# A change to a kernel

A Trainium2 kernel in Tile for eight cores. Each change is traced through the code before it is run; then its result is given, and at the end why.

## The reference

~~~python
import numpy as np
import jax
import jax.numpy as jnp
def _softmax(x, axis=-1):
    return jax.nn.softmax(x, axis=axis)
def _gelu(x):
    return jax.nn.gelu(x, approximate=True)
def _silu(x):
    return jax.nn.silu(x)
def _sigmoid(x):
    return jax.nn.sigmoid(x)
def _layernorm(x, axis=-1, eps=1e-05):
    m = jnp.mean(x, axis=axis, keepdims=True)
    v = jnp.var(x, axis=axis, keepdims=True)
    return (x - m) / jnp.sqrt(v + eps)
def _scatter_add(tgt, idx, src, axis=0):
    return tgt.at[idx].add(src)
def _segment_sum(src, seg, n):
    return jax.ops.segment_sum(src, seg, n)
kernel_name = 'mk_cond_seq_d1_seqx_r4_b30a02'
def setup_float32(seed: int=0):
    np.random.seed(seed)
    _w = jnp.asarray
    def _rec_inputs():
        import jax
        import jax.numpy as jnp
        _rk = jax.random.key(0)
        x = 7.22e-05 + 1 * jax.random.normal(jax.random.fold_in(_rk, 1), (2, 1024, 256), jnp.float32)
        _lenS = 1024 - jax.random.randint(jax.random.fold_in(_rk, 7), (2,), 0, max(1, 1024 // 4) + 1, jnp.int32)
        _lenS2 = 1024 - jax.random.randint(jax.random.fold_in(_rk, 8), (2,), 0, max(1, 1024 // 4) + 1, jnp.int32)
        cond_1024 = 0.0061147 + 1.02565 * jax.random.normal(jax.random.fold_in(_rk, 11), (2, 256), jnp.float32)
        return (x, cond_1024)
    x, cond_1024 = _rec_inputs()
    def _L0_cond_setup():
        import jax, jax.numpy as jnp
        import numpy as np
        DIM = 256
        MLP_RATIO = 4
        EPS = 1e-06
        def rmsnorm(x, w):
            return x * jax.lax.rsqrt(jnp.mean(x * x, axis=-1, keepdims=True) + EPS) * w
        def film(x, cond, w, b):
            ss = cond @ w + b
            scale, shift = jnp.split(ss, 2, axis=-1)
            return x * (1.0 + scale[:, None, :]) + shift[:, None, :]
        key = jax.random.key(0)
        ks = jax.random.split(key, 16)
        B, N, D = (4, 512, DIM)
        H = D * MLP_RATIO
        s = lambda fan_in: 1.0 / np.sqrt(fan_in)
        return {'x': jax.random.normal(ks[0], (B, N, D), jnp.float32), 'cond': jax.random.normal(ks[1], (B, D), jnp.float32), 'norm1_w': jnp.ones((D,), jnp.float32), 'film1_w': jax.random.normal(ks[2], (D, 2 * D), jnp.float32) * s(D), 'film1_b': jnp.zeros((2 * D,), jnp.float32), 'q_w': jax.random.normal(ks[3], (D, D), jnp.float32) * s(D), 'q_b': jnp.zeros((D,), jnp.float32), 'k_w': jax.random.normal(ks[4], (D, D), jnp.float32) * s(D), 'k_b': jnp.zeros((D,), jnp.float32), 'v_w': jax.random.normal(ks[5], (D, D), jnp.float32) * s(D), 'v_b': jnp.zeros((D,), jnp.float32), 'proj_w': jax.random.normal(ks[6], (D, D), jnp.float32) * s(D), 'proj_b': jnp.zeros((D,), jnp.float32), 'norm2_w': jnp.ones((D,), jnp.float32), 'film2_w': jax.random.normal(ks[7], (D, 2 * D), jnp.float32) * s(D), 'film2_b': jnp.zeros((2 * D,), jnp.float32), 'mlp_w1': jax.random.normal(ks[8], (D, H), jnp.float32) * s(D), 'mlp_b1': jnp.zeros((H,), jnp.float32), 'mlp_w2': jax.random.normal(ks[9], (H, D), jnp.float32) * s(H), 'mlp_b2': jnp.zeros((D,), jnp.float32)}
    _L0_cond_all = _L0_cond_setup()
    _L0_cond_in = {k: v for k, v in _L0_cond_all.items() if k in ('norm1_w', 'film1_w', 'film1_b', 'q_w', 'q_b', 'k_w', 'k_b', 'v_w', 'v_b', 'proj_w', 'proj_b', 'norm2_w', 'film2_w', 'film2_b', 'mlp_w1', 'mlp_b1', 'mlp_w2', 'mlp_b2')}
    del _L0_cond_all
    return {'x': x, 'cond_1024': cond_1024, 'L0_cond_norm1_w': _L0_cond_in['norm1_w'], 'L0_cond_film1_w': _L0_cond_in['film1_w'], 'L0_cond_film1_b': _L0_cond_in['film1_b'], 'L0_cond_q_w': _L0_cond_in['q_w'], 'L0_cond_q_b': _L0_cond_in['q_b'], 'L0_cond_k_w': _L0_cond_in['k_w'], 'L0_cond_k_b': _L0_cond_in['k_b'], 'L0_cond_v_w': _L0_cond_in['v_w'], 'L0_cond_v_b': _L0_cond_in['v_b'], 'L0_cond_proj_w': _L0_cond_in['proj_w'], 'L0_cond_proj_b': _L0_cond_in['proj_b'], 'L0_cond_norm2_w': _L0_cond_in['norm2_w'], 'L0_cond_film2_w': _L0_cond_in['film2_w'], 'L0_cond_film2_b': _L0_cond_in['film2_b'], 'L0_cond_mlp_w1': _L0_cond_in['mlp_w1'], 'L0_cond_mlp_b1': _L0_cond_in['mlp_b1'], 'L0_cond_mlp_w2': _L0_cond_in['mlp_w2'], 'L0_cond_mlp_b2': _L0_cond_in['mlp_b2']}
def reference_float32(x, cond_1024, L0_cond_norm1_w, L0_cond_film1_w, L0_cond_film1_b, L0_cond_q_w, L0_cond_q_b, L0_cond_k_w, L0_cond_k_b, L0_cond_v_w, L0_cond_v_b, L0_cond_proj_w, L0_cond_proj_b, L0_cond_norm2_w, L0_cond_film2_w, L0_cond_film2_b, L0_cond_mlp_w1, L0_cond_mlp_b1, L0_cond_mlp_w2, L0_cond_mlp_b2):
    import jax
    import jax.numpy as jnp
    def _L0_cond_ref(x, cond, norm1_w, film1_w, film1_b, q_w, q_b, k_w, k_b, v_w, v_b, proj_w, proj_b, norm2_w, film2_w, film2_b, mlp_w1, mlp_b1, mlp_w2, mlp_b2):
        import jax, jax.numpy as jnp
        import numpy as np
        DIM = 256
        MLP_RATIO = 4
        EPS = 1e-06
        def rmsnorm(x, w):
            return x * jax.lax.rsqrt(jnp.mean(x * x, axis=-1, keepdims=True) + EPS) * w
        def film(x, cond, w, b):
            ss = cond @ w + b
            scale, shift = jnp.split(ss, 2, axis=-1)
            return x * (1.0 + scale[:, None, :]) + shift[:, None, :]
        B, N, D = x.shape
        x_in = x
        h = film(rmsnorm(x, norm1_w), cond, film1_w, film1_b)
        Q = h @ q_w + q_b
        K = h @ k_w + k_b
        V = h @ v_w + v_b
        scores = jnp.einsum('bnd,bmd->bnm', Q, K) * D ** (-0.5)
        attn = jax.nn.softmax(scores, axis=-1)
        out = jnp.einsum('bnm,bmd->bnd', attn, V)
        x = x_in + (out @ proj_w + proj_b)
        x_in = x
        h = film(rmsnorm(x, norm2_w), cond, film2_w, film2_b)
        h = jax.nn.gelu(h @ mlp_w1 + mlp_b1, approximate=False) @ mlp_w2 + mlp_b2
        return x_in + h
    x = _L0_cond_ref(x, cond_1024, L0_cond_norm1_w, L0_cond_film1_w, L0_cond_film1_b, L0_cond_q_w, L0_cond_q_b, L0_cond_k_w, L0_cond_k_b, L0_cond_v_w, L0_cond_v_b, L0_cond_proj_w, L0_cond_proj_b, L0_cond_norm2_w, L0_cond_film2_w, L0_cond_film2_b, L0_cond_mlp_w1, L0_cond_mlp_b1, L0_cond_mlp_w2, L0_cond_mlp_b2)
    return x
_drawn_inputs = setup_float32
def setup_float32(seed=0):
    import zlib
    import numpy as np
    out = dict(_drawn_inputs(seed))
    spreads = {'L0_cond_norm1_w': (1.0, 0.2),
     'L0_cond_film1_b': (0.0, 0.1),
     'L0_cond_q_b': (0.0, 0.1),
     'L0_cond_k_b': (0.0, 0.1),
     'L0_cond_v_b': (0.0, 0.1),
     'L0_cond_proj_b': (0.0, 0.1),
     'L0_cond_norm2_w': (1.0, 0.2),
     'L0_cond_film2_b': (0.0, 0.1),
     'L0_cond_mlp_b1': (0.0, 0.1),
     'L0_cond_mlp_b2': (0.0, 0.1)}
    factors = {}
    for name, (base, spread) in spreads.items():
        noise = np.random.default_rng([zlib.crc32(name.encode()), seed]).standard_normal(out[name].shape)
        drawn = base * np.exp(spread * noise) if base else spread * noise
        out[name] = jnp.asarray(drawn.astype(out[name].dtype))
    for name, factor in factors.items():
        out[name] = (out[name] * factor).astype(out[name].dtype)
    return out
def setup_inputs():
    return {k: jnp.asarray(v).astype(jnp.bfloat16) for k, v in setup_float32(0).items()}
def reference(**inputs):
    out = reference_float32(**{k: v.astype(jnp.float32) for k, v in inputs.items()})
    return jax.tree.map(lambda v: v.astype(jnp.bfloat16), out)
~~~

## The kernel

This version passes the check below.

~~~python
from concourse import bass, mybir
from concourse.libnrt import (
    PhysicalAddress,
    get_dma_mask_from_physical,
    logical_to_physical_core_id,
)
from concourse.masks import make_identity
F32 = mybir.dt.float32
BF16 = mybir.dt.bfloat16
ACT = mybir.ActivationFunctionType
ALU = mybir.AluOpType
AX = mybir.AxisListType
ENG = mybir.EngineType
PRE = "L0_cond_"
def input_shard_spec():
    return {"x": ("core_a", None, None), "cond_1024": ("core_a", None)}
def kernel(tc, ins, outs):
    nc = tc.nc
    out = outs[0]
    x = ins["x"]
    w = {k[len(PRE):]: v for k, v in ins.items() if k.startswith(PRE)}
    cond = ins["cond_1024"]
    with (
        tc.sbuf_pool(name="const", bufs=1) as cp,
        tc.sbuf_pool(name="junk", bufs=6) as jp,
        tc.psum_pool(name="pss", bufs=3) as pss,
        tc.psum_pool(name="psu", bufs=2) as psu,
        tc.psum_pool(name="psm", bufs=3) as psm,
        tc.manual_schedule(),
    ):
        every = cp.tile([128, 2, 7, 256], BF16, name="every")
        groups = [list(range(8))]
        condr = cp.tile([2, 128], BF16, name="condr")
        vecA = cp.tile([6, 128], BF16, name="vecA")
        qbr = cp.tile([4, 128], BF16, name="qbr")
        vecB = cp.tile([14, 128], BF16, name="vecB")
        rowb = cp.tile([128, 2, 256], BF16, name="rowb")
        xr = cp.tile([128, 8, 256], BF16, name="xr")
        own = xr
        wt = {}
        for name, cols in (("q_w", 256), ("k_w", 256), ("v_w", 256), ("proj_w", 256),
                           ("film1_w", 512), ("film2_w", 512), ("mlp_w1", 1024)):
            wt[name] = cp.tile([128, 2, cols], BF16, name=name)
        w2 = cp.tile([128, 8, 256], BF16, name="w2")
        def rows(ap, n):
            return ap[:].rearrange("(r c) -> r c", r=n)
        def wload(eng, name):
            eng.dma_start(out=wt[name][:], in_=w[name][:, :].rearrange("(k p) c -> p k c", p=128))
        wload(nc.scalar, "q_w")
        wload(nc.scalar, "k_w")
        nc.scalar.dma_start(out=condr[:], in_=cond[0, :].rearrange("(r c) -> r c", r=2))
        def film1(eng, half):
            eng.dma_start(out=wt["film1_w"][:, :, half * 256:(half + 1) * 256],
                          in_=w["film1_w"][:, half * 256:(half + 1) * 256].rearrange("(k p) c -> p k c", p=128))
        film1(nc.scalar, 0)
        nc.scalar.preload_act_table_set("natural_log_exp_and_others")
        pid = nc.sync.partition_id()
        for c in range(4):
            nc.sync.dma_start(
                out=xr[:, 2 * c:2 * c + 2, :],
                in_=x[0, bass.ds(((pid + c) % 4) * 256, 256), :].rearrange("(p t) d -> p t d", t=2),
            )
            if c == 1:
                film1(nc.sync, 1)
        wload(nc.sync, "v_w")
        wload(nc.sync, "proj_w")
        wload(nc.sync, "film2_w")
        wload(nc.sync, "mlp_w1")
        nc.sync.dma_start(out=w2[:], in_=w["mlp_w2"][:, :].rearrange("(k p) c -> p k c", p=128))
        wz = cp.tile([128, 512], BF16, name="wz")
        nc.vector.memset(wz[:], 0.0)
        ident = cp.tile([128, 128], BF16, name="ident")
        make_identity(nc, ident[:])
        onec = cp.tile([128, 1], BF16, name="onec")
        nc.vector.memset(onec[:], 1.0)
        epsb = cp.tile([128, 1], F32, name="epsb")
        nc.vector.memset(epsb[:], 1e-6)
        nc.gpsimd.dma_start(out=vecA[2:6, :], in_=rows(w["film1_b"], 4))
        nc.gpsimd.dma_start(out=vecA[0:2, :], in_=rows(w["norm1_w"], 2))
        nc.gpsimd.dma_start(out=qbr[0:2, :], in_=rows(w["q_b"], 2))
        nc.gpsimd.dma_start(out=qbr[2:4, :], in_=rows(w["v_b"], 2))
        def filler(pool, tag):
            p = pool.tile([128, 512], F32, name="wp", tag=tag)
            def fill(n, cols=128):
                for _ in range(n):
                    nc.tensor.matmul(p[:, :cols], lhsT=wz[:, :128], rhs=wz[:, :cols], start=True, stop=True)
            return fill
        with tc.collective(replica_groups=groups, shared_outs=[every[:]], sems=8) as cc:
            nc.gpsimd.dma_start(out=vecB[0:2, :], in_=rows(w["norm2_w"], 2))
            nc.gpsimd.dma_start(out=vecB[2:6, :], in_=rows(w["film2_b"], 4))
            nc.gpsimd.dma_start(out=vecB[6:14, :], in_=rows(w["mlp_b1"], 8))
            nc.gpsimd.dma_start(out=rowb[:, 0, :], in_=w["proj_b"][:].partition_broadcast(128))
            nc.gpsimd.dma_start(out=rowb[:, 1, :], in_=w["mlp_b2"][:].partition_broadcast(128))
            mhalf = cp.tile([128, 1], F32, name="mhalf")
            nc.gpsimd.memset(mhalf[:], -0.5)
            def transpose(dst_ps, src):
                nc.tensor.transpose(dst_ps, src, ident[: src.shape[0], : src.shape[0]])
            def columns(src, n, name):
                p = psm.tile([128, n], BF16, name="colp", tag="m")
                transpose(p[:], src[:])
                c = cp.tile([128, n], F32, name=name)
                nc.vector.tensor_copy(c[:], p[:])
                return c
            def wT(name, engine, pool=psm, tag="m"):
                p = pool.tile([128, 2, 256], BF16, name="wtp", tag=tag)
                for k in range(2):
                    for j in range(2):
                        transpose(p[:, k, j * 128:(j + 1) * 128], wt[name][:, j, k * 128:(k + 1) * 128])
                t = cp.tile([128, 2, 256], BF16, name=name + "T")
                engine(t[:], p[:])
                return t
            def merge(l, r, p, d):
                for j in range(2):
                    nc.tensor.matmul(p, lhsT=l[:, j, d * 128:(d + 1) * 128], rhs=r[:, j, :],
                                     start=(j == 0), stop=(j == 1))
            def film_mm(fw, condc, fps=None, cols=range(4)):
                if fps is None:
                    fps = psm.tile([128, 4], F32, name="fps", tag="m")
                for c in cols:
                    for k in range(2):
                        nc.tensor.matmul(fps[:, c:c + 1], lhsT=fw[:, k, c * 128:(c + 1) * 128],
                                         rhs=condc[:, k:k + 1], start=(k == 0), stop=(k == 1))
                return fps
            def film(fps, bias, nw, tag):
                ss = cp.tile([128, 4], F32, name="fss" + tag)
                nc.vector.tensor_tensor(out=ss[:], in0=fps, in1=bias, op=ALU.add)
                a = cp.tile([128, 2], F32, name="a" + tag)
                nc.vector.scalar_tensor_tensor(out=a[:], in0=ss[:, 0:2], scalar=1.0, in1=nw,
                                               op0=ALU.add, op1=ALU.mult)
                return a, ss[:, 2:4]
            def matvec(lhs, rhs):
                p = psm.tile([128, 2], F32, name="cps", tag="m")
                for m in range(2):
                    for k in range(2):
                        nc.tensor.matmul(p[:, m:m + 1], lhsT=lhs[:, k, m * 128:(m + 1) * 128],
                                         rhs=rhs[:, k:k + 1], start=(k == 0), stop=(k == 1))
                return p
            def sumsq_dve(dst, src, start=0.0):
                j = jp.tile([128, 256], BF16, name="jd", tag="jd")
                nc.vector.tensor_tensor_reduce(out=j[:], in0=src, in1=src, scale=1.0, scalar=start,
                                               op0=ALU.mult, op1=ALU.add, accum_out=dst)
            def sumsq_act(dst, src):
                j = jp.tile([128, 256], BF16, name="ja", tag="ja")
                nc.scalar.activation(out=j[:], in_=src, func=ACT.Square, accum_out=dst)
            def ln_ms(dst, ss):
                nc.scalar.activation(out=dst, in_=ss, func=ACT.Ln, scale=1.0 / 256, bias=epsb[:])
            def rstd_act(dst, lnv, ss):
                ln_ms(lnv, ss)
                nc.scalar.activation(out=dst, in_=lnv, func=ACT.Exp, scale=-0.5)
            xT = cp.tile([128, 2, 8, 128], BF16, name="xT")
            xn = cp.tile([128, 8, 256], BF16, name="xn")
            ssq = cp.tile([128, 8], F32, name="ssq")
            lnv = cp.tile([128, 8], F32, name="lnv")
            rr = cp.tile([128, 8], F32, name="rr")
            def scale_dve(t):
                nc.vector.tensor_scalar(xn[:, t, :], xr[:, t, :], rr[:, t:t + 1], None, op0=ALU.mult)
            def scale_act(t):
                nc.scalar.activation(out=xn[:, t, :], in_=xr[:, t, :], func=ACT.Copy, scale=rr[:, t:t + 1])
            def rstd_keys(c):
                rstd_act(rr[:, 2 * c:2 * c + 2], lnv[:, 2 * c:2 * c + 2], ssq[:, 2 * c:2 * c + 2])
            def xtrans_mm(c):
                p = psm.tile([128, 2, 2, 128], BF16, name="xtp", tag="m")
                for t in range(2):
                    for d in range(2):
                        transpose(p[:, d, t, :], xn[:, 2 * c + t, d * 128:(d + 1) * 128])
                return p
            def xtrans(c, copy):
                p = xtrans_mm(c)
                copy(xT[:, :, 2 * c:2 * c + 2, :], p[:])
            fill = filler(psu, "u")
            fill(4, 512)
            fill(3)
            wqT = wT("q_w", nc.vector.tensor_copy)
            sumsq_act(ssq[:, 0:1], xr[:, 0, :])
            sumsq_dve(ssq[:, 1:2], xr[:, 1, :])
            rstd_keys(0)
            cps = psm.tile([128, 2], BF16, name="condp", tag="m")
            transpose(cps[:], condr[:])
            condc = cp.tile([128, 2], BF16, name="condc")
            nc.vector.tensor_copy(condc[:], cps[:])
            p_wkT = psm.tile([128, 2, 256], BF16, name="wtp", tag="m")
            for k in range(2):
                for j in range(2):
                    transpose(p_wkT[:, k, j * 128:(j + 1) * 128], wt["k_w"][:, j, k * 128:(k + 1) * 128])
            vcA = columns(vecA, 6, "vcA")
            wkT = cp.tile([128, 2, 256], BF16, name="k_wT")
            nc.vector.tensor_copy(wkT[:], p_wkT[:])
            fill(5)
            gp = [pss.tile([128, 256], F32, name="gps", tag="s") for d in range(2)]
            fps1 = film_mm(wt["film1_w"], condc, cols=(0, 1))
            merge(wqT, wkT, gp[0][:], 0)
            ssa = cp.tile([128, 2], F32, name="ssa")
            nc.vector.tensor_tensor(out=ssa[:], in0=fps1[:, 0:2], in1=vcA[:, 2:4], op=ALU.add)
            a1 = cp.tile([128, 2], F32, name="a1")
            nc.vector.scalar_tensor_tensor(out=a1[:], in0=ssa[:], scalar=1.0, in1=vcA[:, 0:2],
                                           op0=ALU.add, op1=ALU.mult)
            fps1s = psm.tile([128, 4], F32, name="fps", tag="m")
            film_mm(wt["film1_w"], condc, fps1s, (2, 3))
            merge(wqT, wkT, gp[1][:], 1)
            qbc_ps = psm.tile([128, 4], BF16, name="qbp", tag="m")
            transpose(qbc_ps[:], qbr[:])
            sumsq_act(ssq[:, 2:3], xr[:, 2, :])
            for t in range(2):
                scale_dve(t)
            G = cp.tile([128, 2, 256], BF16, name="G")
            nc.scalar.activation(out=G[:, 0, :], in_=gp[0][:], func=ACT.Copy, scale=a1[:, 0:1])
            s1 = cp.tile([128, 2], F32, name="s1")
            nc.vector.tensor_tensor(out=s1[:], in0=fps1s[:, 2:4], in1=vcA[:, 4:6], op=ALU.add)
            s1b = cp.tile([128, 2], BF16, name="s1b")
            nc.vector.tensor_copy(s1b[:], s1[:])
            qbc = cp.tile([128, 4], F32, name="qbc")
            nc.vector.tensor_copy(qbc[:], qbc_ps[:])
            nc.vector.tensor_scalar(G[:, 1, :], gp[1][:], a1[:, 1:2], None, op0=ALU.mult)
            sumsq_act(ssq[:, 3:4], xr[:, 3, :])
            rstd_keys(1)
            p_x0 = xtrans_mm(0)
            cqp = matvec(wt["q_w"], s1b)
            nc.vector.tensor_copy(xT[:, :, 0:2, :], p_x0[:])
            cq = cp.tile([128, 2], BF16, name="cq")
            nc.vector.tensor_tensor(out=cq[:], in0=cqp[:], in1=qbc[:, 0:2], op=ALU.add)
            a1s = cp.tile([128, 2], F32, name="a1s")
            nc.vector.tensor_scalar(a1s[:], a1[:], 1.0 / 16, None, op0=ALU.mult)
            fill(2)
            p_wvT = psu.tile([128, 2, 256], BF16, name="wtp", tag="u")
            for k in range(2):
                for j in range(2):
                    transpose(p_wvT[:, k, j * 128:(j + 1) * 128], wt["v_w"][:, j, k * 128:(k + 1) * 128])
            PT = cp.tile([128, 2, 256], BF16, name="PT")
            pps = []
            for e in range(2):
                p = pss.tile([128, 256], F32, name="ptp", tag="s")
                for d in range(2):
                    nc.tensor.matmul(p[:], lhsT=G[:, d, e * 128:(e + 1) * 128], rhs=xT[:, d, 0:2, :],
                                     start=(d == 0), stop=(d == 1))
                pps.append(p)
                if e == 0:
                    gk = matvec(wkT, cq)
            cvp = matvec(wt["v_w"], s1b)
            for t in (5, 7):
                sumsq_act(ssq[:, t:t + 1], xr[:, t, :])
            wvT = cp.tile([128, 2, 256], BF16, name="v_wT")
            nc.scalar.activation(out=wvT[:], in_=p_wvT[:], func=ACT.Copy)
            nc.gpsimd.tensor_scalar(xn[:, 3, :], xr[:, 3, :], rr[:, 3:4], None, op0=ALU.mult)
            scale_dve(2)
            sumsq_dve(ssq[:, 6:7], xr[:, 6, :])
            sumsq_dve(ssq[:, 4:5], xr[:, 4, :])
            gcol = cp.tile([128, 2], F32, name="gcol")
            nc.vector.tensor_tensor(out=gcol[:], in0=gk[:], in1=a1s[:], op=ALU.mult)
            cv = cp.tile([128, 2], F32, name="cv")
            nc.vector.tensor_tensor(out=cv[:], in0=cvp[:], in1=qbc[:, 2:4], op=ALU.add)
            cvb = cp.tile([128, 2, 128], BF16, name="cvb")
            nc.gpsimd.tensor_copy(cvb[:], cv[:].unsqueeze(2).to_broadcast([128, 2, 128]))
            nc.scalar.activation(out=PT[:, 0, :], in_=pps[0][:], func=ACT.Identity,
                                 scale=a1s[:, 0:1], bias=gcol[:, 0:1])
            nc.vector.tensor_scalar(PT[:, 1, :], pps[1][:], a1s[:, 1:2], gcol[:, 1:2],
                                    op0=ALU.mult, op1=ALU.add)
            xtrans(1, nc.vector.tensor_copy)
            small = psm.tile([128, 20], F32, name="small", tag="m")
            film_mm(wt["film2_w"], condc, small[:, 16:20])
            nc.tensor.matmul(small[:, 0:14], lhsT=vecB[:], rhs=ident[:14, :14], start=True, stop=True)
            wvpp = psu.tile([128, 2, 256], F32, name="wvpp", tag="u")
            for d in range(2):
                merge(wvT, wt["proj_w"], wvpp[:, d, :], d)
            cyp = psm.tile([128, 256], F32, name="cyp", tag="m")
            for k in range(2):
                nc.tensor.matmul(cyp[:], lhsT=cvb[:, k, :], rhs=wt["proj_w"][:, k, :], start=(k == 0), stop=(k == 1))
            rstd_act(rr[:, 4:8], lnv[:, 4:8], ssq[:, 4:8])
            xres = cp.tile([128, 2, 256], F32, name="xres")
            cyb = cp.tile([128, 256], F32, name="cyb")
            AT = cp.tile([128, 2, 8, 128], BF16, name="AT")
            def score_tile():
                return pss.tile([128, 4, 128], F32, name="sp", tag="s")
            def scores(p, t, h, js=range(4)):
                for j in js:
                    for e in range(2):
                        nc.tensor.matmul(p[:, j, :], lhsT=xT[:, e, 4 * h + j, :], rhs=PT[:, e, t * 128:(t + 1) * 128],
                                         start=(j == 0 and e == 0), stop=(e == 1), skip_group_check=True)
            def exps(p, t, h):
                nc.scalar.activation(out=AT[:, t, 4 * h:4 * h + 4, :], in_=p[:], func=ACT.Exp)
            ups = [None, None]
            def values(t, h, js=None):
                if h == 0:
                    ups[t] = psu.tile([128, 256], F32, name="ups", tag="u")
                p = ups[t]
                for j in js or range(4 * h, 4 * h + 4):
                    for e in range(2):
                        nc.tensor.matmul(p[:, e * 128:(e + 1) * 128], lhsT=xn[:, j, e * 128:(e + 1) * 128], rhs=AT[:, t, j, :],
                                         start=(j == 0 and e == 0), stop=(j == 7), skip_group_check=True)
            def row_sums(t):
                for j in range(8):
                    nc.tensor.matmul(lps[:, t:t + 1], lhsT=AT[:, t, j, :], rhs=onec[:],
                                     start=(t == 0 and j == 0), stop=(j == 7), skip_group_check=True)
            s00 = score_tile()
            scores(s00, 0, 0)
            scale_dve(4)
            scale_act(5)
            scale_dve(6)
            scale_dve(7)
            vcB = cp.tile([128, 20], F32, name="vcB")
            nc.vector.tensor_copy(vcB[:, 0:14], small[:, 0:14])
            nc.vector.tensor_copy(vcB[:, 16:20], small[:, 16:20])
            cyc = cp.tile([128, 256], F32, name="cyc")
            nc.scalar.activation(out=cyc[:], in_=cyp[:], func=ACT.Copy)
            exps(s00, 0, 0)
            nc.gpsimd.tensor_tensor(out=cyb[:], in0=cyc[:], in1=rowb[:, 0, :], op=ALU.add)
            for t in range(2):
                nc.gpsimd.tensor_tensor(out=xres[:, t, :], in0=own[:, t, :], in1=cyb[:], op=ALU.add)
            xtrans(2, nc.vector.tensor_copy)
            xtrans(3, nc.vector.tensor_copy)
            s10 = score_tile()
            scores(s10, 1, 0)
            exps(s10, 1, 0)
            s01 = score_tile()
            scores(s01, 0, 1)
            exps(s01, 0, 1)
            a2, s2 = film(vcB[:, 16:20], vcB[:, 2:6], vcB[:, 0:2], "2")
            a2r = cp.tile([128, 2], F32, name="a2r")
            nc.vector.tensor_scalar(a2r[:], a2[:], 16.0, None, op0=ALU.mult)
            wvp = cp.tile([128, 2, 256], BF16, name="wvp")
            for d in range(2):
                nc.vector.tensor_scalar(wvp[:, d, :], wvpp[:, d, :], a1[:, d:d + 1], None, op0=ALU.mult)
            values(0, 0)
            s11 = score_tile()
            scores(s11, 1, 1, range(2))
            values(0, 1)
            lps = psm.tile([128, 4], F32, name="lps", tag="m")
            row_sums(0)
            scores(s11, 1, 1, range(2, 4))
            UT = cp.tile([128, 2, 2, 128], BF16, name="UT")
            rL = cp.tile([128, 2], F32, name="rL")
            x1 = cp.tile([128, 2, 256], F32, name="x1")
            h2T = cp.tile([128, 2, 2, 128], BF16, name="h2T")
            ss2 = cp.tile([128, 2], F32, name="ss2")
            r2 = cp.tile([128, 2], F32, name="r2")
            x1b = cp.tile([128, 2, 256], BF16, name="x1b")
            diag = cp.tile([128, 2, 128], BF16, name="diag")
            g = cp.tile([128, 8, 2, 128], BF16, name="g")
            res = cp.tile([128, 2, 256], BF16, name="res")
            x1p = cp.tile([128, 2, 256], F32, name="x1p")
            def collect(t):
                nc.vector.tensor_copy(UT[:, t], ups[t][:].rearrange("p (a b) -> p a b", a=2))
            def project(t, p):
                for e in range(2):
                    nc.tensor.matmul(p[:, 0:256], lhsT=UT[:, t, e, :], rhs=wvp[:, e, :], start=(e == 0), stop=(e == 1))
            def add_residual(t, p):
                nc.vector.scalar_tensor_tensor(out=x1[:, t, :], in0=p[:, 0:256], scalar=rL[:, t:t + 1], in1=xres[:, t, :],
                                               op0=ALU.mult, op1=ALU.add)
            def residual(t, p):
                add_residual(t, p)
                sumsq_dve(ss2[:, t:t + 1], x1[:, t, :], 256e-6)
                nc.gpsimd.tensor_tensor(out=r2[:, t:t + 1], in0=ss2[:, t:t + 1], in1=mhalf[:], op=ALU.pow)
            def residual_out(t):
                nc.gpsimd.tensor_tensor(out=x1p[:, t, :], in0=x1[:, t, :], in1=rowb[:, 1, :], op=ALU.add)
            def norm2_copy(t):
                nc.vector.tensor_copy(x1b[:, t, :], x1[:, t, :])
            def norm2_diag(t):
                nc.vector.tensor_scalar(diag[:, t, :], ident[:], r2[:, t:t + 1], None, op0=ALU.mult)
            def norm2(t):
                ps = []
                for d in range(2):
                    p = psm.tile([128, 128], F32, name="x2p", tag="m")
                    nc.tensor.matmul(p[:], lhsT=x1b[:, t, d * 128:(d + 1) * 128], rhs=diag[:, t, :], start=True, stop=True)
                    ps.append(p)
                nc.vector.tensor_scalar(h2T[:, 0, t, :], ps[0][:], a2r[:, 0:1], s2[:, 0:1], op0=ALU.mult, op1=ALU.add)
                nc.scalar.activation(out=h2T[:, 1, t, :], in_=ps[1][:], func=ACT.Identity,
                                     scale=a2r[:, 1:2], bias=s2[:, 1:2])
            def up_bias(i):
                p = pss.tile([128, 4, 128], F32, name="m1p", tag="s")
                nc.scalar.activation(out=p[:], in_=vcB[:, 6 + 4 * i:10 + 4 * i].unsqueeze(2).to_broadcast([128, 4, 128]),
                                     func=ACT.Copy)
                return p
            def up(t, i, p):
                for j in range(4):
                    for d in range(2):
                        c = (i * 4 + j) * 128
                        nc.tensor.matmul(p[:, j, :], lhsT=wt["mlp_w1"][:, d, c:c + 128], rhs=h2T[:, d, t, :],
                                         start=False, stop=(d == 1), skip_group_check=True)
                nc.scalar.activation(out=g[:, 4 * i:4 * i + 4, t, :], in_=p[:], func=ACT.Gelu)
            def down(t, p, js, start, stop):
                for k, j in enumerate(js):
                    nc.tensor.matmul(p[:, 0:256], lhsT=g[:, j, t, :], rhs=w2[:, j, :],
                                     start=start and k == 0, stop=stop and k == len(js) - 1)
            def finish(t, p):
                nc.vector.tensor_tensor(out=res[:, t, :], in0=p[:, 0:256], in1=x1p[:, t, :], op=ALU.add)
            good = cp.tile([128, 2, 2], BF16, name="good")
            count = cp.tile([1, 1], mybir.dt.int32, name="count")
            def redo():
                nc.scalar.preload_act_table_set("natural_log_exp_and_others")
                A = cp.tile([128, 2, 8, 128], BF16, name="A")
                mx = cp.tile([128, 2, 8], F32, name="mx")
                ST = cp.tile([128, 8, 128], F32, name="ST")
                mrow = cp.tile([1, 8, 128], BF16, name="mrow")
                nm = cp.tile([128, 2], F32, name="nm")
                L2 = cp.tile([128, 2, 2], F32, name="L2")
                lnL = cp.tile([128, 2], F32, name="lnL")
                ln2 = cp.tile([128, 1], F32, name="ln2")
                sc = cp.tile([128, 256], F32, name="sc")
                eps256 = cp.tile([128, 1], F32, name="eps256")
                nc.gpsimd.memset(eps256[:], 256e-6)
                room = [psu.tile([128, 512], F32, name="room", tag="u") for h in range(2)]
                def copy(dst, src):
                    nc.scalar.activation(out=dst, in_=src, func=ACT.Copy)
                for t in range(2):
                    for h, p in enumerate(room):
                        p4 = p[:].rearrange("p (a b) -> p a b", a=4)
                        scores(p4, t, h)
                        copy(ST[:, 4 * h:4 * h + 4, :], p4)
                    nc.gpsimd.tensor_reduce(out=mrow[:], in_=ST[:], axis=AX.C, op=ALU.max)
                    for j in range(8):
                        nc.tensor.matmul(room[0][:, j:j + 1], lhsT=mrow[:, j, :], rhs=onec[0:1, :],
                                         start=(j == 0), stop=True, skip_group_check=True)
                    copy(mx[:, t, :], room[0][:, 0:8])
                    for j in range(1, 8):
                        nc.gpsimd.tensor_scalar(mx[:, t, 0:1], mx[:, t, 0:1], mx[:, t, j:j + 1], None, op0=ALU.max)
                    nc.gpsimd.tensor_scalar(nm[:, t:t + 1], mx[:, t, 0:1], -1.0, None, op0=ALU.mult)
                    for h, p in enumerate(room):
                        for e in range(2):
                            nc.tensor.matmul(p[:], lhsT=PT[:, e, t * 128:(t + 1) * 128],
                                             rhs=xT[:, e, 4 * h:4 * h + 4, :], start=(e == 0), stop=(e == 1))
                    for h, p in enumerate(room):
                        nc.scalar.activation(out=A[:, t, 4 * h:4 * h + 4, :], in_=p[:].rearrange("p (a b) -> p a b", a=4),
                                             func=ACT.Exp, bias=nm[:, t:t + 1], accum_out=L2[:, t, h:h + 1])
                    nc.scalar.activation(out=lnL[:, t:t + 1], in_=L2[:, t, 0:1], func=ACT.Ln, bias=L2[:, t, 1:2])
                    nc.scalar.activation(out=rL[:, t:t + 1], in_=lnL[:, t:t + 1], func=ACT.Exp, scale=-1.0)
                    for h, p in enumerate(room):
                        for j in range(4):
                            nc.tensor.matmul(p[:, j * 128:(j + 1) * 128], lhsT=A[:, t, 4 * h + j, :], rhs=ident[:],
                                             start=(j == 0), stop=True, skip_group_check=True)
                        copy(AT[:, t, 4 * h:4 * h + 4, :], p[:].rearrange("p (a b) -> p a b", a=4))
                    for j in range(8):
                        for e in range(2):
                            nc.tensor.matmul(room[0][:, e * 128:(e + 1) * 128], lhsT=xn[:, j, e * 128:(e + 1) * 128],
                                             rhs=AT[:, t, j, :], start=(j == 0 and e == 0), stop=(j == 7), skip_group_check=True)
                    copy(UT[:, t], room[0][:, 0:256].rearrange("p (a b) -> p a b", a=2))
                project(0, room[1])
                nc.scalar.activation(out=sc[:], in_=room[1][:, 0:256], func=ACT.Copy, scale=rL[:, 0:1])
                nc.gpsimd.tensor_tensor(out=x1[:, 0, :], in0=sc[:], in1=xres[:, 0, :], op=ALU.add)
                sumsq_act(ss2[:, 0:1], x1[:, 0, :])
                nc.scalar.activation(out=ln2[:], in_=ss2[:, 0:1], func=ACT.Ln, bias=eps256[:])
                nc.scalar.activation(out=r2[:, 0:1], in_=ln2[:], func=ACT.Exp, scale=-0.5)
                nc.scalar.preload_act_table_set("gelu_and_others")
                copy(x1b[:, 0, :], x1[:, 0, :])
                nc.scalar.activation(out=diag[:, 0, :], in_=ident[:], func=ACT.Copy, scale=r2[:, 0:1])
                for d, p in enumerate(room):
                    nc.tensor.matmul(p[:, 0:128], lhsT=x1b[:, 0, d * 128:(d + 1) * 128], rhs=diag[:, 0, :], start=True, stop=True)
                    nc.scalar.activation(out=h2T[:, d, 0, :], in_=p[:, 0:128], func=ACT.Identity,
                                         scale=a2r[:, d:d + 1], bias=s2[:, d:d + 1])
            def inverse(t):
                nc.vector.reciprocal(rL[:, t:t + 1], lps[:, t:t + 1])
            collect(0)
            inverse(0)
            y0 = psm.tile([128, 256], F32, name="yp", tag="m")
            project(0, y0)
            u00 = up_bias(0)
            u01 = up_bias(1)
            exps(s11, 1, 1)
            nc.scalar.preload_act_table_set("gelu_and_others")
            residual(0, y0)
            norm2_copy(0)
            values(1, 0)
            row_sums(1)
            nc.vector.tensor_scalar(good[:, 0, :], lps[:, 0:2], 1e25, None, op0=ALU.is_le)
            nc.vector.tensor_scalar(good[:, 1, :], lps[:, 0:2], 1e-25, None, op0=ALU.is_ge)
            inverse(1)
            values(1, 1, (4, 5, 6))
            for i in range(4):
                nc.tensor.matmul(lps[0:1, 2:3], lhsT=good[:, i // 2, i % 2:i % 2 + 1], rhs=onec[:],
                                 start=False, stop=(i == 3), skip_group_check=True)
            values(1, 1, (7,))
            fill = filler(psu, "u")
            fill(4)
            nc.vector.tensor_copy(count[:], lps[0:1, 2:3])
            norm2_diag(0)
            collect(1)
            norm2(0)
            fill(6)
            y1 = psm.tile([128, 256], F32, name="yp", tag="m")
            rows_good = nc.values_load(count[:1, :1], engines=[ENG.PE, ENG.Pool, ENG.Activation], min_val=0, max_val=512,
                                       skip_runtime_bounds_check_because="a count of ones")
            with tc.If(rows_good < 512, preferred_fallthrough_block=False):
                redo()
            project(1, y1)
            u11 = up_bias(1)
            up(0, 0, u00)
            up(0, 1, u01)
            residual(1, y1)
            norm2_copy(1)
            norm2_diag(1)
            residual_out(0)
            residual_out(1)
            u10 = up_bias(0)
            d0, d1 = (psu.tile([128, 512], F32, name="m2p", tag="u") for t in range(2))
            down(0, d0, range(4), True, False)
            norm2(1)
            down(0, d0, range(4, 8), False, True)
            finish(0, d0)
            up(1, 1, u11)
            up(1, 0, u10)
            down(1, d1, range(4, 8), True, False)
            down(1, d1, range(4), False, True)
            finish(1, d1)
            oflat = out[:, :, :].rearrange("b n d -> (b n) d").rearrange("(r p t) d -> p t r d", p=128, t=2)
            sets = (((1, 2), (3, 4, 5, 6), (7,)), ((1, 2), (3,), (4,), (5, 6), (7,)))
            first = (0, 3)
            for arm in tc.SwitchCoreId([ENG.Pool, ENG.SP, ENG.Activation], n=128):
                rank = arm.logical % 8
                if rank == 0:
                    cc.wait_entry_barrier(synchronizes=[every[:]])
                    def arrive(t, k):
                        inc = 0
                        for r in sets[t][k]:
                            src = logical_to_physical_core_id(arm.logical + r)
                            inc += get_dma_mask_from_physical(src, arm.pa.phys).bit_count()
                        cc.wait_inc(cc.sems[first[t] + k], inc, acquire=[every[:, t, sets[t][k][0] - 1:sets[t][k][-1]]])
                    def store(eng, t, k):
                        lo, hi = sets[t][k][0], sets[t][k][-1] + 1
                        eng.dma_start(out=oflat[:, t, lo:hi], in_=every[:, t, lo - 1:hi - 1])
                    for t in range(2):
                        for k in range(len(sets[t])):
                            arrive(t, k)
                    nc.sync.dma_start(out=oflat[:, 0, 0], in_=res[:, 0, :])
                    store(nc.sync, 0, 0)
                    store(nc.sync, 0, 1)
                    store(nc.scalar, 0, 2)
                    nc.scalar.dma_start(out=oflat[:, 1, 0], in_=res[:, 1, :])
                    store(nc.sync, 1, 0)
                    store(nc.scalar, 1, 2)
                    store(nc.sync, 1, 3)
                    store(nc.scalar, 1, 1)
                    store(nc.sync, 1, 4)
                else:
                    root = PhysicalAddress.from_phys(logical_to_physical_core_id(arm.logical - rank))
                    mask = get_dma_mask_from_physical(arm.pa.phys, root.phys)
                    for t in range(2):
                        k = [rank in ranks for ranks in sets[t]].index(True)
                        cc.remote_dma(every[:, t, rank - 1], res[:, t, :], remote_sem=cc.sems[first[t] + k], pid=root.pnc,
                                      routing_id=root.rid, dma_engine_mask=mask)
~~~

## The check

Each version is built for the chip and then run in the instruction-level simulator with its race detector on. The run must end, and the outputs must be finite and agree with the reference within bounds. A version can fail by a data race, a semaphore race, a deadlock, NaN or inf, wrong values, a read of memory that it has not written, or a refusal by the build. The simulator fills memory that was never written with NaN and refuses most reads of bytes that still belong to an earlier tile. Tile gives a tile its slot at its first write; tiles of one tag take their slots in the order in which the code first writes them, while other ready work may be reordered; a deadlock over slots is found when the kernel is built.

## Change 1, to the kernel above

~~~diff
--- before.py
+++ after.py
@@ -250,6 +250,7 @@
             nc.vector.tensor_tensor(out=cv[:], in0=cvp[:], in1=qbc[:, 2:4], op=ALU.add)
             cvb = cp.tile([128, 2, 128], BF16, name="cvb")
             nc.gpsimd.tensor_copy(cvb[:], cv[:].unsqueeze(2).to_broadcast([128, 2, 128]))
+            rstd_act(rr[:, 4:8], lnv[:, 4:8], ssq[:, 4:8])
             nc.scalar.activation(out=PT[:, 0, :], in_=pps[0][:], func=ACT.Identity,
                                  scale=a1s[:, 0:1], bias=gcol[:, 0:1])
             nc.vector.tensor_scalar(PT[:, 1, :], pps[1][:], a1s[:, 1:2], gcol[:, 1:2],
@@ -264,7 +265,6 @@
             cyp = psm.tile([128, 256], F32, name="cyp", tag="m")
             for k in range(2):
                 nc.tensor.matmul(cyp[:], lhsT=cvb[:, k, :], rhs=wt["proj_w"][:, k, :], start=(k == 0), stop=(k == 1))
-            rstd_act(rr[:, 4:8], lnv[:, 4:8], ssq[:, 4:8])
             xres = cp.tile([128, 2, 256], F32, name="xres")
             cyb = cp.tile([128, 256], F32, name="cyb")
             AT = cp.tile([128, 2, 8, 128], BF16, name="AT")
@@ -291,7 +291,7 @@
                     nc.tensor.matmul(lps[:, t:t + 1], lhsT=AT[:, t, j, :], rhs=onec[:],
                                      start=(t == 0 and j == 0), stop=(j == 7), skip_group_check=True)
             s00 = score_tile()
-            scores(s00, 0, 0)
+            scores(s00, 0, 0, range(2))
             scale_dve(4)
             scale_act(5)
             scale_dve(6)
@@ -301,11 +301,12 @@
             nc.vector.tensor_copy(vcB[:, 16:20], small[:, 16:20])
             cyc = cp.tile([128, 256], F32, name="cyc")
             nc.scalar.activation(out=cyc[:], in_=cyp[:], func=ACT.Copy)
-            exps(s00, 0, 0)
             nc.gpsimd.tensor_tensor(out=cyb[:], in0=cyc[:], in1=rowb[:, 0, :], op=ALU.add)
             for t in range(2):
                 nc.gpsimd.tensor_tensor(out=xres[:, t, :], in0=own[:, t, :], in1=cyb[:], op=ALU.add)
             xtrans(2, nc.vector.tensor_copy)
+            scores(s00, 0, 0, range(2, 4))
+            exps(s00, 0, 0)
             xtrans(3, nc.vector.tensor_copy)
             s10 = score_tile()
             scores(s10, 1, 0)
@@ -456,12 +457,12 @@
             exps(s11, 1, 1)
             nc.scalar.preload_act_table_set("gelu_and_others")
             residual(0, y0)
-            norm2_copy(0)
             values(1, 0)
             row_sums(1)
             nc.vector.tensor_scalar(good[:, 0, :], lps[:, 0:2], 1e25, None, op0=ALU.is_le)
             nc.vector.tensor_scalar(good[:, 1, :], lps[:, 0:2], 1e-25, None, op0=ALU.is_ge)
             inverse(1)
+            norm2_copy(0)
             values(1, 1, (4, 5, 6))
             for i in range(4):
                 nc.tensor.matmul(lps[0:1, 2:3], lhsT=good[:, i // 2, i % 2:i % 2 + 1], rhs=onec[:],
@@ -470,13 +471,13 @@
             fill = filler(psu, "u")
             fill(4)
             nc.vector.tensor_copy(count[:], lps[0:1, 2:3])
+            rows_good = nc.values_load(count[:1, :1], engines=[ENG.PE, ENG.Pool, ENG.Activation], min_val=0, max_val=512,
+                                       skip_runtime_bounds_check_because="a count of ones")
             norm2_diag(0)
             collect(1)
             norm2(0)
             fill(6)
             y1 = psm.tile([128, 256], F32, name="yp", tag="m")
-            rows_good = nc.values_load(count[:1, :1], engines=[ENG.PE, ENG.Pool, ENG.Activation], min_val=0, max_val=512,
-                                       skip_runtime_bounds_check_because="a count of ones")
             with tc.If(rows_good < 512, preferred_fallthrough_block=False):
                 redo()
             project(1, y1)
@@ -496,9 +497,13 @@
             finish(0, d0)
             up(1, 1, u11)
             up(1, 0, u10)
-            down(1, d1, range(4, 8), True, False)
-            down(1, d1, range(4), False, True)
-            finish(1, d1)
+            halves = ((d1, slice(0, 128)), (psm.tile([128, 128], F32, name="m2q", tag="m"), slice(128, 256)))
+            for js in (range(4, 8), range(4)):
+                for p, c in halves:
+                    for j in js:
+                        nc.tensor.matmul(p[:, 0:128], lhsT=g[:, j, 1, :], rhs=w2[:, j, c], start=(j == 4), stop=(j == 3))
+            for p, c in halves:
+                nc.vector.tensor_tensor(out=res[:, 1, c], in0=p[:, 0:128], in1=x1p[:, 1, c], op=ALU.add)
             oflat = out[:, :, :].rearrange("b n d -> (b n) d").rearrange("(r p t) d -> p t r d", p=128, t=2)
             sets = (((1, 2), (3, 4, 5, 6), (7,)), ((1, 2), (3,), (4,), (5, 6), (7,)))
             first = (0, 3)
~~~

### Trace

1. Hunks in order.
 - `rstd_act(rr[:, 4:8], ...)` moves ahead of the `PT[:, 0, :]` activation; it touches `ssq`, `lnv`, `rr` on ScalarE.
 - `scores(s00, 0, 0)` splits into j 0–1 and j 2–3, the second part after `xtrans(2)`; it touches a `pss` bank of tag "s".
 - `exps(s00, 0, 0)` moves behind that second part, after the `cyc` copy.
 - `norm2_copy(0)` moves behind `inverse(1)` on VectorE; it touches `x1b[:, 0]`.
 - `values_load` of `count` moves ahead of `norm2_diag(0)`; it touches registers on PE, Pool and Activation.
 - `down(1, ...)` and `finish(1, ...)` become two 128-column halves, one in `d1`, one in a new `psm` tile `m2q` of tag "m".

2. Moved `rstd_act`. Are all four sums written first? `for t in (5, 7): sumsq_act(...)` writes columns 5 and 7 on ScalarE, and `sumsq_dve(ssq[:, 6:7]...)` and `sumsq_dve(ssq[:, 4:5]...)` write 6 and 4 on VectorE. All four stand earlier in the code, so Tile records the read after them. Could ScalarE now block VectorE in a ring? The two VectorE sums follow `scale_dve(2)`, which needs `rr[:, 2:3]` from `rstd_keys(1)`, older on ScalarE. They need nothing from `PT[:, 0, :]` or later. No cycle arises, and the first readers of `rr[:, 4:8]` (`scale_dve(4)` and so on) still come later.

3. Split scores, accumulation bits. With `range(2)`, the first matmul (j=0, e=0) has `start=True`; (0,1), (1,0) and (1,1) have start False. With `range(2, 4)`, all four have start False. Does j=2, e=0 add to old data? The Trainium skill's PSUM page states that a `first_mm` matmul clears the bits of the whole 2 KiB bank over the quadrants written, and that a later matmul without it overwrites where the bit is clear. The output is 128 partitions, so all quadrants are cleared; columns 256–511 stay clear until j=2 and then j=3 reach their own 128 of them, where e=0 overwrites and e=1 adds. The matmuls between belong to `xtrans(2)` in a `psm` tile, another bank, so they cannot clear or set these bits.

4. Split scores, inputs. j=2 and 3 read `xT[:, e, 2..3, :]`, written by `xtrans(1, nc.vector.tensor_copy)`; j=0 and 1 read the `p_x0` copy. Both precede. `exps(s00)` reads all 512 columns after the second part in program order, so nothing unwritten is read.

5. Does the delayed `exps(s00)` close a ring? ScalarE: `scale_act(5)`, `cyc`, `exps(s00)`, `exps(s10)`. PE: half of s00, `xtrans(2)` transposes, the other half, `xtrans(3)`, s10, s01. The transposes of `xtrans(2)` need `xn[:, 4]` from VectorE and `xn[:, 5]` from `scale_act(5)`, which stands ahead of `exps(s00)`. No PE instruction before the second half waits on `exps(s00)`.
 Slots of tag "m": `xtp`(1), `small`, `cyp` fill three; `xtp`(2) takes the one freed by the VectorE copy of `xtp`(1); `xtp`(3) takes that of `small`, freed by the two `vcB` copies, which precede the `xtrans(2)` copy on VectorE. `lps` takes that of `cyp`, freed by `cyc`.

6. Slots of tag "s", three: gps0→0, gps1→1, ptp0→2, ptp1→0, s00→1, s10→2, s01→0, s11→1, u00→2, u01→0, u11→1, u10→2. The order is unchanged. s11 needs `exps(s00)`; it is first written after `values(0, 0)`, which itself reads that `AT`. The bias seed in `up_bias` with `start=False` needs set bits: slots 2, 0 and 1 were last fully written by s10, s01 and s11, each four j of 128 columns, and u10 follows u00. The seeds remain added to, not overwritten.

7. Moved `norm2_copy(0)`. VectorE now waits for `row_sums(1)` before the copy. `row_sums(1)` needs `exps(s11, 1, 1)` and earlier PE work; does any of it need `x1b`? The first reader is `norm2(0)`, whose matmuls come after the fills. No ring. `redo`'s write to `x1b[:, 0]` still follows both the copy and those matmuls.

8. Moved `values_load`. `nc.vector.tensor_copy(count[:], lps[0:1, 2:3])` stands on the line before, so `count` is written first. PE and Activation now wait earlier. VectorE's path to `count` needs the four `good` matmuls (earlier on PE), `row_sums(1)` (earlier) and `exps(s11)` (earlier on ScalarE). Pool's earlier `r2` pow depends on VectorE's `ss2`, before that path. Nothing before `count` needs an instruction behind the loads: `norm2_diag(0)` and `collect(1)` follow it. The value is then held over `norm2(0)` and `fill(6)`; nothing printed rewrites `rows_good` before `tc.If`. How the builder holds registers is not in the printed lines. The copy of `count` and the comparison value 512 are unchanged.

9. Tag "m" from there: lps→A, y0→B, x2p0→C, x2p1→B after `add_residual(0)`, y1→A after the `count` copy, the second x2p pair→C and B, then `m2q`→A. A's last reader is `add_residual(1, y1)`, long before. The C and B owners are freed by VectorE's and ScalarE's `h2T` writes. `m2q` meets no later holder.

10. Halves. For js=4..7, `d1` receives j=4 with start True, then 5, 6, 7; `m2q` the same. For js=0..3 both add, j=3 with stop. So each sums eight products. Do the interleaved groups clear each other? `d1` is a `psu` tile and `m2q` a `psm` tile, so banks differ and each start clears only its own. Operands: `w2[:, j, c]` is [128,128] for c 0:128 and 128:256; outputs are [128,128] float32 of 512 bytes.
 The j=4..7 inputs come from `up(1, 1, u11)`, j=0..3 from `up(1, 0, u10)`, both earlier.

11. The new adds. `res[:, 1, c]` takes `p[:, 0:128]` plus `x1p[:, 1, c]`: one PSUM and one SBUF input on VectorE, legal, and the two c cover all 256 columns. `x1p[:, 1]` comes from `residual_out(1)`. The later store and `remote_dma` read `res[:, 1, :]` whole, after both writes; semaphores and `sets` are untouched. PSUM stays 3+2+3 = 8 banks.

12. Weighing: no fault was met. The riskiest access is s00's late columns written without start, closed by `start=(j == 0 and e == 0)` clearing the whole bank with no other start there between. Second is the longer-held register, whose source line is written directly before its load. The forecast is a pass.

Verdict before the run: it passes the check (chance of passing: 91 in 100).

### Result

The version passed the check.

## Why change 1 passed

A near version gave wrong values:

~~~text
AssertionError: relative error 2.249680e-01 > 2e-2
assert 0.22496802110066422 < 0.02
~~~

From that version to this one:

~~~diff
--- before.py
+++ after.py
@@ -498,14 +498,11 @@
             up(1, 1, u11)
             up(1, 0, u10)
-            halves = [slice(0, 128), slice(128, 256)]
-            def down_half(c, js, start):
-                for k, j in enumerate(js):
-                    nc.tensor.matmul(d1[:, c], lhsT=g[:, j, 1, :], rhs=w2[:, j, c], start=start and k == 0,
-                                     stop=not start and k == len(js) - 1, skip_group_check=True)
-            for c in halves:
-                down_half(c, range(4, 8), True)
-            for c in halves:
-                down_half(c, range(4), False)
-                nc.vector.tensor_tensor(out=res[:, 1, c], in0=d1[:, c], in1=x1p[:, 1, c], op=ALU.add)
+            halves = ((d1, slice(0, 128)), (psm.tile([128, 128], F32, name="m2q", tag="m"), slice(128, 256)))
+            for js in (range(4, 8), range(4)):
+                for p, c in halves:
+                    for j in js:
+                        nc.tensor.matmul(p[:, 0:128], lhsT=g[:, j, 1, :], rhs=w2[:, j, c], start=(j == 4), stop=(j == 3))
+            for p, c in halves:
+                nc.vector.tensor_tensor(out=res[:, 1, c], in0=p[:, 0:128], in1=x1p[:, 1, c], op=ALU.add)
             oflat = out[:, :, :].rearrange("b n d -> (b n) d").rearrange("(r p t) d -> p t r d", p=128, t=2)
             sets = (((1, 2), (3, 4, 5, 6), (7,)), ((1, 2), (3,), (4,), (5, 6), (7,)))
~~~

The easiest place to break is the last product of tile t=1, where two column halves are open at once. For both halves the matmuls for j=4..7 are issued before either half receives j=0..3. The line that keeps this right is `halves = ((d1, slice(0, 128)), (psm.tile([128, 128], F32, name="m2q", tag="m"), slice(128, 256)))`: the halves lie in tiles of two pools, so in two PSUM banks.

The near version used the same issue order but put both halves in `d1[:, c]`. The rule comes from the Trainium skill's PSUM page: a matmul that starts a group clears the written-bits of its whole 2 KiB bank over the quadrants it writes, and a later matmul without start overwrites where the bit is clear. The second half's start therefore cleared the bits of columns 0–127. There j=0 then replaced the sum of j=4..7, leaving four of eight products; columns 128–255 kept all eight. No instruction faults, so the outcome is finite but wrong, in keeping with `0.22496802110066422 < 0.02`. The message does not name the columns; the near version's printed lines do, since `start=start and k == 0` is true once for each half of `d1`. Besides the banks, the printed diff only drops `skip_group_check=True` and moves the first half's add behind the second half's last matmuls.

The other split, `scores(s00, 0, 0, range(2, 4))`, is safe because it issues no second start in its bank.

On a chip. No chip run of this version is shown, and a pass in the simulator leaves that open.

The trace in hindsight. The forecast was right. Step 10 decided it: it asked whether the interleaved groups clear each other and closed this with "`d1` is a `psu` tile and `m2q` a `psm` tile, so banks differ", which is exactly what the near version lacked. Step 12 named s00's late columns as riskiest, although the near run failed at the halves. One detail of step 7 is false: the matmuls of `norm2(0)` come after `fill(4)` but ahead of `fill(6)`, not after both fills; its conclusion stands, because they still follow the moved `norm2_copy(0)`. Recounted: tag "m" does bring `m2q` to the slot of `y1`, last read by `add_residual(1, y1)`; tag "s" gives `u10` the slot of `u00`; the pools take 3+2+3 = 8 banks. Step 8 left open how the builder holds `rows_good` from the earlier `values_load` to `tc.If`; the pass settles that for the simulator only.

To carry over. When an accumulation is split into column groups whose matmuls interleave, check that each group with its own start lies in its own PSUM bank, or that only the first matmul in the shared bank has start. Disjoint columns alone do not protect a partial sum.
